# A change to a kernel

A Trainium2 kernel in raw Bass. Each change is traced through the code before it is run; then its result is given, and at the end why.

## The inputs

From the reference program:

~~~python
kernel_name = 'mk_prb_d1_jaxref_r4_d9dd17'
~~~

The reference program's inputs, by name, type and shape:

~~~text
L0_attn_x: float32 [8, 1024, 256]
L0_attn_Wq: float32 [256, 256]
L0_attn_Wk: float32 [128, 256]
L0_attn_Wv: float32 [128, 256]
L0_attn_Wo: float32 [256, 256]
L0_attn_bo: float32 [256]
L0_ffn_weight_q: int8 [256, 256]
L0_ffn_weight_scale: float32 [256]
L0_ffn_bias: float32 [256]
~~~

## The kernel

This version passes the check below. Parts that the changes do not touch are left out, as marked.

~~~python
from contextlib import ExitStack
import numpy as np
import concourse.bass as bass
import concourse.mybir as mybir
from concourse.alu_op_type import AluOpType as ALU
F32 = mybir.dt.float32
BF16 = mybir.dt.bfloat16
I8 = mybir.dt.int8
I32 = mybir.dt.int32
ACT = mybir.ActivationFunctionType
AX_X = mybir.AxisListType.X
P = 128
BATCH, SEQ, EMBED = 8, 1024, 256
HEADS, KV_HEADS, HEAD_DIM = 16, 8, 16
GROUP = HEADS // KV_HEADS
TOKENS = BATCH * SEQ
TILES = TOKENS // P
UNITS = BATCH * KV_HEADS
BLOCKS = SEQ // P
HALF = SEQ // 2
EC = EMBED // P
PARTS = 3
QK_CHUNKS = 3
STRIP = 32
STRIPS = P // STRIP
PAIRS = ((3, 0, 0, 0, 1), (2, 1, 0, 0, 1), (1, 2, 0, 0, 0))
SPLIT_ROWS = sum(p[0] for p in PAIRS) * HEAD_DIM
ALIBI_ROWS = 3 * BLOCKS
ROW_K = SPLIT_ROWS + ALIBI_ROWS
MAX_ROWS = 2
COL_K = ROW_K + MAX_ROWS
V_COLS = 32
MAXIMA = MAX_ROWS * GROUP * BLOCKS
LN_EPS = 1e-5
Q_EPS = 1e-6
Q_MAX = 127.0
ROUND = 12582912.0
SCALE = HEAD_DIM ** -0.5
PREP_AHEAD = 11
X_AHEAD = PREP_AHEAD + 3
NORMED = 3
SCALES = 4
OUT_BEHIND = 9
BANKS = 3
RING = 32
TURN = 32
QUARTER = SEQ // 4
PBUFS = 4
SETS = 4
SLOTS = 2 * BLOCKS
def flags_of(u):
    return dict(
        turns=u + PREP_AHEAD < TILES,
        made=0 < u and u - 1 + PREP_AHEAD < TILES,
        normed=u + 1 + PREP_AHEAD < TILES,
        stats=u + 2 + PREP_AHEAD < TILES,
        prev=u > 0,
        proj=u >= OUT_BEHIND,
        next_x=u + X_AHEAD < TILES,
        next_att=u + 1 >= OUT_BEHIND,
        row_heads=max(0, min(GROUP, UNITS - 1 - u)),
        row_set=u + 3 < UNITS,
        last=u == UNITS - 1,
    )
def ring_places():
    places = {}
    for u in range(UNITS):
        f = flags_of(u)
        for c in range(BLOCKS):
            items = [(u, c, e, h) for e in range(GROUP) for h in range(2)]
            if c == 1:
                items += [(u, "outputs")] * (f["made"] or f["proj"])
                items += [(u, "turns")] * f["turns"] + [(u, "qkv")] * f["made"]
            if c == 5 and not f["last"]:
                items.insert(3, (u, "maxima"))
            for item in items:
                places[item] = len(places)
    return places
PLACE = ring_places()
SET_LOADS = (1 + GROUP) * len(PAIRS) + 1
WHOLE_SET = SET_LOADS + 1
def alibi_rows():
    tok = np.arange(SEQ)
    block, inside = tok // P, tok % P
    onehot = (block[None, :] == np.arange(BLOCKS)[:, None]).astype(np.float64)
    far = np.arange(BLOCKS)[:, None] - block[None, :]
    q = np.stack([2.0 ** -(1 + e) * np.concatenate([onehot, onehot, onehot * inside])
                  for e in range(GROUP)], 1)
    one = np.concatenate([-float(P) * abs(far), np.sign(far) * inside[None, :], -np.sign(far) * 1.0])
    k = np.stack([np.concatenate([4.0 ** -g * one, np.ones((MAX_ROWS, SEQ))])
                  for g in range(KV_HEADS)])
    dist = -abs(np.arange(P)[:, None] - np.arange(P)[None, :]).astype(np.float64)
    d = np.stack([np.concatenate([2.0 ** -(GROUP * g + e + 1) * dist for e in range(GROUP)], 1)
                  for g in range(KV_HEADS)])
    return [a.astype(np.dtype("bfloat16")) for a in (q, k, d)]
def build(nc, x, wqk_t, wv_t, wo_t, w8_t, w_scale, bias_attn, bias_lin, q_alibi, k_alibi, diag,
          eye, parts_dram, att_dram, out):
    ctx = ExitStack()
    with ctx:
        def sb(name, shape, dt=F32):
            return ctx.enter_context(nc.sbuf_tensor(name, shape, dt))
        def sem(name):
            return ctx.enter_context(nc.semaphore(name))
# ... lines 104 to 111 left out
        eye_f = sb("eye_f", [P, P])
        eye_b = sb("eye_b", [P, P], BF16)
        half_pow = sb("half_pow", [P, 1])
        base = sb("base", [P, RING, EMBED])
        stats = sb("stats", [P, 2, 6])
        mean_var = sb("mean_var", [P, 2, 2])
        rstd = sb("rstd", [P, 2, 2])
        xn = sb("xn", [P, NORMED, EMBED])
        amax = sb("amax", [P, 2, 1])
        xscale = sb("xscale", [P, SCALES, 1])
        xinv = sb("xinv", [P, SCALES, 1])
        xround = sb("xround", [P, EMBED])
        xq = sb("xq", [P, 2, EMBED], BF16)
        xn_t = sb("xn_t", [P, 2, EC, P])
        xq_t = sb("xq_t", [P, 2, EC, P], BF16)
# ... lines 127 to 130 left out
        proj = sb("proj", [P, 2, EMBED])
# ... lines 132 to 148 left out
        ps_row = [ctx.enter_context(nc.psum_tensor(f"ps_row{i}", [P, SEQ], F32)) for i in range(2)]
        ps_ring = [ctx.enter_context(nc.psum_tensor(f"ps_ring{i}", [P, HALF], F32))
                   for i in range(BANKS)]
        ps_pv = ctx.enter_context(nc.psum_tensor("ps_pv", [P, HALF], F32))
        early = [(ps_row[i][:, 0:HALF], ps_row[i][:, HALF:SEQ]) for i in range(2)]
        def ring_bank(*item):
            return ps_ring[PLACE[item] % BANKS][:, :]
        def max_turn(bank):
            return bank.bitcast(BF16)[0:MAXIMA, 0:P]
        def xq_turn(bank):
            return bank.bitcast(BF16)[:, 2 * EMBED:3 * EMBED]
        def turned_blocks():
            return pv_turned[:, :].rearrange("p (i k c) -> p i k c", i=2, c=TURN)
        def last_bank(t):
            banks = [ps_row[i][:, h * HALF:(h + 1) * HALF] for i in range(2) for h in range(2)]
            banks += [ps_ring[0], ps_ring[1], ps_pv, ps_ring[2]]
            return banks[t % BLOCKS][:, 0:EMBED]
# ... lines 166 to 170 left out
        w8_ready = sem("w8_ready")
        first_x_loaded = [sem(f"first_x_loaded{i}") for i in range(2)]
        x_loaded = sem("x_loaded")
        stats_ready = sem("stats_ready")
        rstd_ready = sem("rstd_ready")
        xn_ready = sem("xn_ready")
        xscale_ready = sem("xscale_ready")
        xq_ready = sem("xq_ready")
        xn_turned = sem("xn_turned")
        xn_t_ready = sem("xn_t_ready")
        qkv_made = sem("qkv_made")
# ... lines 182 to 187 left out
        xq_turned = sem("xq_turned")
        xq_t_ready = sem("xq_t_ready")
        lin_made = sem("lin_made")
# ... lines 191 to 199 left out
        ring_filled = sem("ring_filled")
        ring_freed = sem("ring_freed")
# ... lines 202 to 217 left out
        CONSTS = 16 * 5
        ALIBI = 16
        def wait(eng, s, value):
            if value > 0:
                eng.wait_ge(s, value)
        def wait_filled(eng, *item):
            eng.wait_ge(ring_filled, PLACE[item] + 1)
        def wait_freed(eng, *item):
            eng.wait_ge(ring_freed, PLACE[item] + 1)
        def wait_xq_turned(eng, t):
            if t >= PREP_AHEAD:
                wait_filled(eng, t - PREP_AHEAD, "turns")
            else:
                wait(eng, xq_turned, t + 1)
        def wait_lin_kept(eng, t):
            u = t - PREP_AHEAD + 1
            if t < PREP_AHEAD:
                wait(eng, lin_scaled, t + 1)
            elif flags_of(u)["proj"]:
                eng.wait_ge(lin_scaled, PREP_AHEAD + u - OUT_BEHIND + 1)
            else:
                wait_freed(eng, u, "outputs")
        def run_units(unit):
            for u in range(UNITS):
                unit(u, flags_of(u))
        def set_count(u, slot, loads):
            return 16 * (WHOLE_SET * ((u - slot) // SETS) + loads)
        def staggered(step):
            for k in range(PREP_AHEAD + 1):
                step(k if k < PREP_AHEAD else None, k - 1 if k else None, k % 2)
        block = ctx.enter_context(nc.Block())
        @block.sync
        def _(sp):
            def load_x(t):
                sp.dma_start(base[:, t % RING, :],
                             x[bass.ds(t * P, P), :]).then_inc(x_loaded, 16)
            def store_parts(t, par):
                wait(sp, low_ready, t + 1)
                sp.dma_start(parts_dram.rearrange("p m (c t) -> p (m c) t", c=QK_CHUNKS)[
                    :, :, bass.ds(t * P, P)],
                    parts[:, par, :, :].rearrange("p m (c n) -> p (m c) n", n=P)).then_inc(
                        parts_stored[par], 16)
            def wait_parts(tiles, par):
                wait(sp, parts_stored[0], 16 * ((tiles + par) // 2))
                wait(sp, parts_stored[1], 16 * ((tiles - par) // 2))
            def load_set(u, slot):
                g, tok = u % KV_HEADS, (u // KV_HEADS) * SEQ
                def rows(dst, chunk, row, pick):
                    at = 0
                    for n, q_part, q_step, k_part, k_step in PAIRS:
                        part, step = (q_part, q_step) if pick == "q" else (k_part, k_step)
                        src = parts_dram[bass.ds(row, HEAD_DIM), part:part + (n if step else 1),
                                         bass.ds(chunk * TOKENS + tok, SEQ)]
                        if not step:
                            src = src.broadcast_to([HEAD_DIM, n, SEQ])
                        sp.dma_start(dst[at:at + n * HEAD_DIM, :], src).then_inc(
                            set_loaded[slot], 16)
                        at += n * HEAD_DIM
                pairs = KV_HEADS // (QK_CHUNKS - 1)
                rows(k_set[:, slot, :], QK_CHUNKS - 1, g * HEAD_DIM, "k")
                for e in range(GROUP):
                    rows(q_set[:, slot, e, :], g // pairs, (g % pairs * GROUP + e) * HEAD_DIM, "q")
                sp.dma_start(k_set[SPLIT_ROWS:COL_K, slot, :],
                             k_alibi[bass.ds(g, 1), :, :].rearrange("a r s -> (a r) s")).then_inc(
                                 set_loaded[slot], 16)
            def place_max(u, slot):
                if u == 0:
                    sp.wait_ge(max_t_ready, 1)
                else:
                    wait_freed(sp, u - 1, "maxima")
                sp.dma_start(q_set[ROW_K:COL_K, slot, :, :].rearrange(
                    "m e (a r) -> m (e a) r", r=P),
                    neg_max_t[:, :]).then_inc(set_loaded[slot], 16)
            def store_att(u):
                wait(sp, att_unit_ready, u + 1)
                for e in range(GROUP):
                    dst = att_dram[bass.ds((u % KV_HEADS * GROUP + e) * HEAD_DIM, HEAD_DIM),
                                   bass.ds(u // KV_HEADS * SEQ, SEQ)]
                    sp.dma_start(dst.rearrange("d (j n) -> j d n", n=QUARTER),
                                 att_unit[e * P // GROUP:(e + 1) * P // GROUP, :]).then_inc(
                                     att_stored, 16)
            def load_att_t(t, par):
                wait(sp, att_stored, 16 * GROUP * (t // BLOCKS + 1) * BLOCKS)
                if t >= 2:
                    wait_filled(sp, t - 2 + OUT_BEHIND, "outputs")
                sp.dma_start(att_t[:, par, :, :], att_dram[:, bass.ds(t * P, P)].rearrange(
                    "(c p) n -> p c n", p=P)).then_inc(att_t_loaded[par], 16)
# ... lines 305 to 315 left out
            for dst, src in ((wscale, w_scale), (bias, bias_attn), (bias2, bias_lin)):
                sp.dma_start(dst[:, :], src.unsqueeze(0).broadcast_to([P, EMBED])).then_inc(
                    consts_loaded, 16)
            sp.dma_start(q_set[SPLIT_ROWS:ROW_K, :, :, :].rearrange("r s e n -> r s (e n)"),
                         q_alibi.rearrange("r e n -> r (e n)").unsqueeze(1).broadcast_to(
                             [ALIBI_ROWS, SETS, GROUP * SEQ])).then_inc(alibi_loaded, 16)
            sp.dma_start(near_bias[:, :, :], diag.rearrange("g p n -> p g n")).then_inc(
                near_loaded, 16)
            def next_x(t):
                wait(sp, x_loaded, 16 * (t - X_AHEAD))
                load_x(t)
            for t in range(BLOCKS):
                store_parts(t, t % 2)
            wait_parts(BLOCKS, 0)
            for u in range(3):
                load_set(u, u)
                store_parts(BLOCKS + u, (BLOCKS + u) % 2)
            place_max(0, 0)
            def unit(u, f):
                if f["next_x"]:
                    next_x(u + X_AHEAD)
                if f["prev"]:
                    store_att(u - 1)
                if f["made"]:
                    store_parts(u - 1 + PREP_AHEAD, (u - 1 + PREP_AHEAD) % 2)
                if not f["last"]:
                    place_max(u + 1, (u + 1) % SETS)
                if f["row_set"]:
                    tiles = min(u + PREP_AHEAD, TILES)
                    wait_parts(tiles, tiles % 2)
                    if u > 0:
                        wait_filled(sp, u - 1, BLOCKS - 1, GROUP - 1, 1)
                    load_set(u + 3, (u + 3) % SETS)
                if f["next_att"]:
                    load_att_t(u + 1 - OUT_BEHIND, (u + 1 - OUT_BEHIND) % 2)
                if f["proj"]:
                    store_out(u - OUT_BEHIND, (u - OUT_BEHIND) % 2)
            def store_out(t, par):
                wait(sp, out_ready, t + 1)
                sp.dma_start(out[bass.ds(t * P, P), :], out_tile[:, par, :]).then_inc(
                    out_stored[par], 16)
# ... lines 357 to 371 left out
        def _(pool):
            pool.memset(half_pow[:, :], -0.5).then_inc(consts_made, 1)
            pool.memset(v_unit[:, :, :, HEAD_DIM + 1:V_COLS], 0.0).then_inc(consts_made, 1)
            pool.memset(v_unit[:, :, :, HEAD_DIM:HEAD_DIM + 1], 1.0).then_inc(consts_made, 1)
            pool.wait_ge(consts_made, 3)
            def find_rstd(t, par):
                wait(pool, stats_ready, 2 * (t + 1))
                wait(pool, xn_ready, t - 1)
                pool.tensor_scalar(rstd[:, par, 0:1], mean_var[:, par, 1:2], LN_EPS, 1.0, ALU.add,
                                   ALU.mult).then_inc(rstd_ready, 1)
                wait(pool, rstd_ready, 2 * t + 1)
                pool.tensor_tensor(rstd[:, par, 1:2], rstd[:, par, 0:1], half_pow[:, :],
                                   ALU.pow).then_inc(rstd_ready, 1)
            def find_low(t, par):
                wait(pool, middle_ready, t + 1)
                pool.tensor_tensor(parts[:, par, 2, :], rest[:, par, :], parts[:, par, 1, :],
                                   ALU.subtract).then_inc(low_ready, 1)
            def add_linear(t, par):
                here = base[:, t % RING, :]
                wait_lin_kept(pool, t)
                pool.tensor_tensor(here, here, bias[:, :], ALU.add).then_inc(base_ready, 1)
                wait(pool, base_ready, 2 * t + 1)
                pool.tensor_tensor(here, here, lin[:, par, :], ALU.add).then_inc(base_ready, 1)
            def gather_v(u, par):
                wait(pool, pv_done, BLOCKS * (u - 1))
                src = v_all[:, bass.ds((u // KV_HEADS) % (RING // BLOCKS) * BLOCKS, BLOCKS),
                            bass.ds(u % KV_HEADS * HEAD_DIM, HEAD_DIM)]
                pool.tensor_copy(v_unit[:, par, :, 0:HEAD_DIM], src).then_inc(v_unit_ready, 1)
# ... lines 400 to 413 left out
                find_rstd(t, t % 2)
            gather_v(0, 0)
            pool.wait_ge(near_ready, 1)
            def weigh_near(u, c):
                wait_freed(pool, u, c, GROUP - 1, 1)
                here = probs[:, c % PBUFS, :, c * P:(c + 1) * P]
                pool.tensor_tensor(here, here, near[:, u % KV_HEADS, :].rearrange(
                    "p (e n) -> p e n", e=GROUP), ALU.mult).then_inc(weighted, 1)
            def split_max(u):
                pool.wait_ge(row_max_found, BLOCKS * GROUP * (u + 1))
                if u >= 2:
                    wait_filled(pool, u - 2, "maxima")
                maxima = row_max[:, u % 2, :, :].rearrange("p e a -> p (e a)")
                pool.tensor_copy(neg_max[:, 0, :], maxima).then_inc(max_split, 1)
                pool.wait_ge(max_split, 2 * u + 1)
                pool.tensor_tensor(neg_max[:, 1, :], maxima, neg_max[:, 0, :],
                                   ALU.subtract).then_inc(max_split, 1)
            def round_scaled(t):
                pool.wait_ge(xscale_ready, 3 * (t + 1))
                pool.wait_ge(xq_ready, 2 * t)
                pool.tensor_scalar(xround[:, :], xn[:, t % NORMED, :], xinv[:, t % SCALES, :],
                                   ROUND, ALU.mult, ALU.add).then_inc(xq_ready, 1)
            def keep_rounded(t):
                pool.wait_ge(xq_ready, 2 * t + 1)
                wait_xq_turned(pool, t - 2)
                pool.tensor_scalar(xq[:, t % 2, :], xround[:, :], -ROUND, Q_MAX, ALU.add,
                                   ALU.min).then_inc(xq_ready, 1)
            def split_high(t):
                wait_freed(pool, t - PREP_AHEAD + 1, "qkv")
                wait(pool, parts_stored[t % 2], 16 * (t // 2))
                pool.tensor_copy(parts[:, t % 2, 0, :], qk[:, t % 2, :]).then_inc(high_ready, 1)
                pool.wait_ge(high_ready, t + 1)
                pool.tensor_tensor(rest[:, t % 2, :], qk[:, t % 2, :], parts[:, t % 2, 0, :],
                                   ALU.subtract).then_inc(rest_ready, 1)
            def split_middle(t):
                pool.wait_ge(rest_ready, t + 1)
                pool.tensor_copy(parts[:, t % 2, 1, :], rest[:, t % 2, :]).then_inc(
                    middle_ready, 1)
                find_low(t, t % 2)
            def weigh_linear(t):
                wait_lin_kept(pool, t)
                pool.tensor_tensor(lin[:, t % 2, :], lin[:, t % 2, :], wscale[:, :],
                                   ALU.mult).then_inc(lin_weighted, 1)
                pool.wait_ge(lin_weighted, t - PREP_AHEAD + 1)
                add_linear(t, t % 2)
            def finish(t):
                wait_freed(pool, t + OUT_BEHIND, "outputs")
                pool.wait_ge(base_ready, 2 * (t + 1))
                wait(pool, out_stored[t % 2], 16 * (t // 2))
                pool.tensor_tensor(out_tile[:, t % 2, :], proj[:, t % 2, :], base[:, t % RING, :],
                                   ALU.add).then_inc(out_ready, 1)
            def unit(u, f):
                t = u + PREP_AHEAD
                for c in range(BLOCKS):
                    weigh_near(u, c)
                    if c == 1 and f["made"]:
                        split_high(t - 1)
                    if c == 2 and f["made"]:
                        split_middle(t - 1)
                    if c == 3 and f["normed"]:
                        round_scaled(t + 1)
                    if c == 3 and not f["last"]:
                        split_max(u + 1)
                    if c == 4 and f["normed"]:
                        keep_rounded(t + 1)
                    if c == 4 and f["proj"]:
                        finish(u - OUT_BEHIND)
                    if c == 5 and f["made"]:
                        weigh_linear(t - 1)
                    if c == 5 and not f["last"]:
                        pool.wait_ge(v_kept, ((u + 1) // KV_HEADS + 1) * BLOCKS)
                        gather_v(u + 1, (u + 1) % 2)
                    if c == 6 and f["stats"]:
                        find_rstd(t + 2, t % 2)
            run_units(unit)
        @block.vector
        def _(dve):
            def x_at(t):
                return base[:, t % RING, :]
            def find_stats(t, par):
                wait(dve, rstd_ready, 2 * (t - 1))
                dve.bn_stats(stats[:, par, :], x_at(t)).then_inc(stats_ready, 1)
                wait(dve, stats_ready, 2 * t + 1)
                dve.bn_aggr(mean_var[:, par, :], stats[:, par, :]).then_inc(stats_ready, 1)
            def normalise(t, par):
                dve.wait_ge(stats_ready, 2 * t + 2)
                dve.wait_ge(rstd_ready, 2 * (t + 1))
                wait(dve, xq_ready, 2 * (t - NORMED + 1))
                wait(dve, xn_turned, t - NORMED + 1)
                dve.tensor_scalar(xn[:, t % NORMED, :], x_at(t), mean_var[:, par, 0:1],
                                  rstd[:, par, 1:2], ALU.subtract, ALU.mult).then_inc(xn_ready, 1)
            def find_largest(t, par):
                dve.wait_ge(xn_ready, t + 1)
                dve.tensor_reduce(amax[:, par, :], xn[:, t % NORMED, :], AX_X, ALU.max,
                                  apply_absolute_value=True).then_inc(xscale_ready, 1)
            def find_scale(t, par):
                dve.wait_ge(xscale_ready, 3 * t + 1)
                if t >= SCALES:
                    wait_lin_kept(dve, t - SCALES)
                dve.tensor_scalar(xscale[:, t % SCALES, :], amax[:, par, :], Q_EPS, 1.0 / Q_MAX, ALU.max,
                                  ALU.mult).then_inc(xscale_ready, 1)
                dve.wait_ge(xscale_ready, 3 * t + 2)
                dve.reciprocal(xinv[:, t % SCALES, :], xscale[:, t % SCALES, :]).then_inc(xscale_ready, 1)
            def quantise(t, par):
                dve.wait_ge(xscale_ready, 3 * (t + 1))
                wait(dve, xq_ready, 2 * t)
                dve.tensor_scalar(xround[:, :], xn[:, t % NORMED, :], xinv[:, t % SCALES, :], ROUND, ALU.mult,
                                  ALU.add).then_inc(xq_ready, 1)
                dve.wait_ge(xq_ready, 2 * t + 1)
                wait(dve, xq_turned, t - 1)
                dve.tensor_scalar(xq[:, par, :], xround[:, :], -ROUND, Q_MAX, ALU.add,
                                  ALU.min).then_inc(xq_ready, 1)
            def find_rest(t, par, bank):
                dve.wait_ge(high_ready, t + 1)
                wait(dve, low_ready, t - 1)
                dve.tensor_tensor(rest[:, par, :], bank[:, 0:QK_CHUNKS * P], parts[:, par, 0, :],
                                  ALU.subtract).then_inc(rest_ready, 1)
# ... lines 531 to 568 left out
            def split_first_max():
# ... lines 570 to 573 left out
                dve.tensor_tensor(neg_max[:, 1, :], maxima, neg_max[:, 0, :],
                                  ALU.subtract).then_inc(max_split, 1)
            t = PREP_AHEAD
            find_stats(t, t % 2)
            normalise(t, t % 2)
            find_largest(t, t % 2)
            find_scale(t, t % 2)
            quantise(t, t % 2)
            find_stats(t + 1, (t + 1) % 2)
            for e in range(GROUP):
                for qb in range(BLOCKS):
# ... lines 585 to 588 left out
            def turn_pv(u):
                dve.wait_ge(pv_done, BLOCKS * (u + 1))
                wait(dve, norm_done, u)
                dve.transpose(pv_turned[:, :], ps_pv[:, :]).then_inc(pv_read, 1)
# ... lines 593 to 608 left out
            def turn_back(u):
                dve.wait_ge(norm_done, u + 1)
                wait(dve, att_stored, 16 * GROUP * u)
                dve.transpose(att_unit[:, :], att_normed[:, :]).then_inc(att_unit_ready, 1)
            def unit(u, f):
                t = u + PREP_AHEAD
                for c in range(BLOCKS):
                    for i in (2 * c, 2 * c + 1):
                        if i < BLOCKS and f["row_heads"] >= 1:
                            reduce_block(u + 1, (u + 1) % 2, 1, i)
                        if i >= BLOCKS and f["row_heads"] >= 2:
                            reduce_block(u + 2, u % 2, 0, i - BLOCKS)
                        if i == 2 and f["prev"]:
                            turn_pv(u - 1)
                    if c == 1 and f["prev"]:
                        find_rsum(u - 1)
                        norm(u - 1)
                    if c == 1 and f["normed"]:
                        normalise(t + 1, (t + 1) % 2)
                        find_largest(t + 1, (t + 1) % 2)
                        find_scale(t + 1, (t + 1) % 2)
                    if c == 1 and f["stats"]:
                        wait(dve, x_loaded, 16 * (t + 2 - X_AHEAD + 1))
                        find_stats(t + 2, t % 2)
                    if c == 1 and f["prev"]:
                        turn_back(u - 1)
# ... lines 635 to 645 left out
        def _(act):
            def keep_xn_t(t, bank):
                act.wait_ge(xn_turned, t + 1)
                wait(act, qkv_made, t - 1)
                act.activation(xn_t[:, t % 2, :, :].rearrange("p c n -> p (c n)"), bank[:, 0:EMBED],
                               ACT.Copy).then_inc(xn_t_ready, 1)
# ... lines 652 to 658 left out
            def find_middle(t, par):
                act.wait_ge(rest_ready, t + 1)
                act.activation(parts[:, par, 1, :], rest[:, par, :], ACT.Copy).then_inc(
                    middle_ready, 1)
            def keep_xq_t(t, bank):
                act.wait_ge(xq_turned, t + 1)
                wait(act, lin_made, t - 1)
                act.activation(xq_t[:, t % 2, :, :].rearrange("p c n -> p (c n)"),
                               bank.bitcast(BF16)[:, 0:EMBED], ACT.Copy).then_inc(xq_t_ready, 1)
# ... lines 668 to 677 left out
            def keep_first_max():
                act.wait_ge(max_turned, 1)
                act.activation(neg_max_t[:, :], max_turn(ps_ring[0][:, :]),
                               ACT.Copy).then_inc(max_t_ready, 1)
# ... lines 682 to 692 left out
            def keep_qkv_whole(u):
                t, bank = u + PREP_AHEAD - 1, ring_bank(u, "qkv")
                wait_filled(act, u, "qkv")
                act.activation(v_all[:, t % RING, :], bank[:, QK_CHUNKS * P:], ACT.Copy).then_inc(
                    v_kept, 1)
                act.wait_ge(low_ready, t - 1)
                act.activation(qk[:, t % 2, :], bank[:, 0:QK_CHUNKS * P], ACT.Copy).then_inc(
                    ring_freed, 1)
            def keep_outputs(u, f):
                bank = ring_bank(u, "outputs")
                wait_filled(act, u, "outputs")
                if f["made"]:
                    t = u + PREP_AHEAD - 1
                    act.wait_ge(base_ready, 2 * (t - 1))
                    act.activation(lin[:, t % 2, :], bank[:, 0:EMBED], ACT.Copy,
                                   scale=xscale[:, t % SCALES, :]).then_inc(
                                       lin_scaled if f["proj"] else ring_freed, 1)
                if f["proj"]:
                    done = u - OUT_BEHIND
                    wait(act, out_ready, done - 1)
                    act.activation(proj[:, done % 2, :], bank[:, EMBED:2 * EMBED],
                                   ACT.Copy).then_inc(ring_freed, 1)
            def keep_turns(u):
                t, bank = u + PREP_AHEAD, ring_bank(u, "turns")
                wait_filled(act, u, "turns")
                act.activation(xn_t[:, t % 2, :, :].rearrange("p c n -> p (c n)"), bank[:, 0:EMBED],
                               ACT.Copy).then_inc(xn_t_ready, 1)
                act.activation(xq_t[:, t % 2, :, :].rearrange("p c n -> p (c n)"), xq_turn(bank),
                               ACT.Copy).then_inc(ring_freed, 1)
            def keep_maxima(u):
                wait_filled(act, u, "maxima")
                act.wait_ge(set_loaded[u % SETS], set_count(u, u % SETS, WHOLE_SET))
                act.activation(neg_max_t[:, :], max_turn(ring_bank(u, "maxima")),
                               ACT.Copy).then_inc(ring_freed, 1)
            def unit(u, f):
                for c in range(BLOCKS):
                    for e in range(GROUP):
                        for h in range(2):
                            if (c, e, h) == (5, 1, 1) and not f["last"]:
                                keep_maxima(u)
                            exps(u, c, e, h)
                    if c == 1:
                        if f["made"] or f["proj"]:
                            keep_outputs(u, f)
                        if f["turns"]:
                            keep_turns(u)
                        if f["made"]:
                            keep_qkv_whole(u)
            act.wait_ge(qkv_made, PREP_AHEAD)
            act.wait_ge(lin_made, PREP_AHEAD)
            run_units(unit)
        @block.tensor
        def _(pe):
# ... lines 746 to 805 left out
            def turn_max(u, bank):
                pe.wait_ge(max_split, 2 * (u + 1))
                return pe.transpose(max_turn(bank), neg_max[:, :, :].rearrange("p m a -> p (m a)"),
                                    eye_b[:, :])
            def wait_row_set(u, slot):
                pe.wait_ge(set_loaded[slot], set_count(u, slot, SET_LOADS))
# ... lines 812 to 824 left out
            def take_bank(*item):
                wait(pe, ring_freed, PLACE[item] - BANKS + 1)
                return ring_bank(*item)
# ... lines 828 to 849 left out
            def qkv_whole(u):
                t, bank = u + PREP_AHEAD - 1, take_bank(u, "qkv")
                pe.wait_ge(xn_t_ready, t + 1)
                for m in range(QK_CHUNKS):
                    for c in range(EC):
                        pe.matmul(bank[:, m * P:(m + 1) * P], wqk[:, c, m * P:(m + 1) * P],
                                  xn_t[:, t % 2, c, :], start=(c == 0), stop=(c == EC - 1))
                for c in range(EC):
                    mm = pe.matmul(bank[:, QK_CHUNKS * P:], xn_t[:, t % 2, c, :], wv[:, c, :],
                                   start=(c == 0), stop=(c == EC - 1))
                mm.then_inc(ring_filled, 1)
            def outputs(u, f):
                bank = take_bank(u, "outputs")
                if f["made"]:
                    t = u + PREP_AHEAD - 1
                    wait_freed(pe, u - 1, "turns")
                    for c in range(EC):
                        mm = pe.matmul(bank[:, 0:EMBED], xq_t[:, t % 2, c, :], w8[:, c, :],
                                       start=(c == 0), stop=(c == EC - 1))
                if f["proj"]:
                    done = u - OUT_BEHIND
                    pe.wait_ge(att_t_loaded[done % 2], 16 * (done // 2 + 1))
                    for c in range(EC):
                        mm = pe.matmul(bank[:, EMBED:2 * EMBED], att_t[:, done % 2, c, :],
                                       wo[:, c, :], start=(c == 0), stop=(c == EC - 1))
                mm.then_inc(ring_filled, 1)
            def turns(u):
                t, bank = u + PREP_AHEAD, take_bank(u, "turns")
                pe.wait_ge(xn_ready, t + 1)
                for c in range(EC):
                    mm = pe.transpose(bank[:, c * P:(c + 1) * P],
                                      xn[:, t % NORMED, c * P:(c + 1) * P], eye_f[:, :])
                mm.then_inc(xn_turned, 1)
                pe.wait_ge(xq_ready, 2 * (t + 1))
                for c in range(EC):
                    mm = pe.transpose(xq_turn(bank)[:, c * P:(c + 1) * P],
                                      xq[:, t % 2, c * P:(c + 1) * P], eye_b[:, :])
                mm.then_inc(ring_filled, 1)
            def unit(u, f):
                for c in range(BLOCKS):
                    if c == 0:
                        pe.wait_ge(set_loaded[u % SETS], set_count(u, u % SETS, WHOLE_SET))
                    col_half(u, c, 0, 0)
                    col_half(u, c, 0, 1)
                    ahead_row_block(u, f, 2 * c)
                    col_half(u, c, 1, 0)
                    if c == 5 and not f["last"]:
                        turn_max(u + 1, take_bank(u, "maxima")).then_inc(ring_filled, 1)
                    if c >= 2:
                        pv_block(u, u % 2, c - 2)
                    elif f["prev"]:
                        pv_block(u - 1, (u - 1) % 2, BLOCKS - 2 + c)
                    col_half(u, c, 1, 1)
                    ahead_row_block(u, f, 2 * c + 1)
                    if c == 1:
                        if f["made"] or f["proj"]:
                            outputs(u, f)
                        if f["turns"]:
                            turns(u)
                        if f["made"]:
                            qkv_whole(u)
            run_units(unit)
# ... lines 912 to 935 left out
def kernel(**inputs):
    import concourse.bacc as bacc
    from concourse.bass_utils import run_bass_kernel_spmd
    def arr(name):
        return np.asarray(inputs[name])
    q_al, k_al, dg = alibi_rows()
    arrays = {
        "x": np.ascontiguousarray(arr("L0_attn_x").reshape(TOKENS, EMBED)),
        "wqk_t": np.ascontiguousarray(
            np.concatenate([arr("L0_attn_Wq"), arr("L0_attn_Wk")], 0).T),
        "wv_t": np.ascontiguousarray(arr("L0_attn_Wv").T),
        "wo_t": np.ascontiguousarray(arr("L0_attn_Wo").T),
# ... lines 948 to 957 left out
    aps = [nc.dram_tensor(n, a.shape, mybir.dt.from_np(a.dtype), kind="ExternalInput").ap()
           for n, a in arrays.items()]
    parts_dram = nc.dram_tensor("parts_dram", (P, PARTS, QK_CHUNKS * TOKENS), BF16).ap()
    att_dram = nc.dram_tensor("att_dram", (EMBED, TOKENS), F32).ap()
    out = nc.dram_tensor("out", (TOKENS, EMBED), F32, kind="ExternalOutput").ap()
    build(nc, *aps, parts_dram, att_dram, out)
    r = run_bass_kernel_spmd(nc, [arrays], core_ids=[0])
    return r.results[0]["out"].reshape(BATCH, SEQ, EMBED)
~~~

## The check

Each version is built for the chip and then run in the instruction-level simulator with its race detector on. The run must end, and the outputs must be finite and agree with the reference within bounds. A version can fail by a data race, a semaphore race, a deadlock, NaN or inf, wrong values, a read of memory that it has not written, or a refusal by the build. The simulator fills memory that was never written with NaN and refuses most reads of bytes that still belong to an earlier tile.

## Change 1, to the kernel above

~~~diff
--- before.py
+++ after.py
@@ -39,6 +39,8 @@
 PREP_AHEAD = 11
 X_AHEAD = PREP_AHEAD + 3
 NORMED = 3
+TOKEN = 4
+MEAN, VAR, RSTD, XINV = range(TOKEN)
 SCALES = 4
 OUT_BEHIND = 9
 BANKS = 3
@@ -50,7 +52,7 @@
 SLOTS = 2 * BLOCKS
 def flags_of(u):
     return dict(
-        turns=u + PREP_AHEAD < TILES,
+        turned=u + PREP_AHEAD < TILES,
         made=0 < u and u - 1 + PREP_AHEAD < TILES,
         normed=u + 1 + PREP_AHEAD < TILES,
         stats=u + 2 + PREP_AHEAD < TILES,
@@ -70,7 +72,7 @@
             items = [(u, c, e, h) for e in range(GROUP) for h in range(2)]
             if c == 1:
                 items += [(u, "outputs")] * (f["made"] or f["proj"])
-                items += [(u, "turns")] * f["turns"] + [(u, "qkv")] * f["made"]
+                items += [(u, "qkv")] * f["made"]
             if c == 5 and not f["last"]:
                 items.insert(3, (u, "maxima"))
             for item in items:
@@ -93,8 +95,8 @@
     d = np.stack([np.concatenate([2.0 ** -(GROUP * g + e + 1) * dist for e in range(GROUP)], 1)
                   for g in range(KV_HEADS)])
     return [a.astype(np.dtype("bfloat16")) for a in (q, k, d)]
-def build(nc, x, wqk_t, wv_t, wo_t, w8_t, w_scale, bias_attn, bias_lin, q_alibi, k_alibi, diag,
-          eye, parts_dram, att_dram, out):
+def build(nc, x, x_t, wqk_t, wv_t, wo_t, w8_t, w_scale, bias_attn, bias_lin, q_alibi, k_alibi, diag,
+          eye, parts_dram, token_dram, att_dram, out):
     ctx = ExitStack()
     with ctx:
         def sb(name, shape, dt=F32):
@@ -114,12 +116,14 @@
         half_pow = sb("half_pow", [P, 1])
         base = sb("base", [P, RING, EMBED])
         stats = sb("stats", [P, 2, 6])
-        mean_var = sb("mean_var", [P, 2, 2])
-        rstd = sb("rstd", [P, 2, 2])
+        token = sb("token", [P, SCALES, TOKEN])
+        token_b = sb("token_b", [P, 2, TOKEN, P])
+        var = sb("var", [P, 2])
         xn = sb("xn", [P, NORMED, EMBED])
         amax = sb("amax", [P, 2, 1])
         xscale = sb("xscale", [P, SCALES, 1])
-        xinv = sb("xinv", [P, SCALES, 1])
+        xt = sb("xt", [P, SCALES, EC, P])
+        xt_step = sb("xt_step", [P, 2, EC, P])
         xround = sb("xround", [P, EMBED])
         xq = sb("xq", [P, 2, EMBED], BF16)
         xn_t = sb("xn_t", [P, 2, EC, P])
@@ -171,6 +175,12 @@
         w8_ready = sem("w8_ready")
         first_x_loaded = [sem(f"first_x_loaded{i}") for i in range(2)]
         x_loaded = sem("x_loaded")
+        xt_loaded = [sem(f"xt_loaded{i}") for i in range(2)]
+        token_stored = sem("token_stored")
+        token_loaded = [sem(f"token_loaded{i}") for i in range(2)]
+        xt_shifted = sem("xt_shifted")
+        xt_scaled = sem("xt_scaled")
+        xt_rounded = sem("xt_rounded")
         stats_ready = sem("stats_ready")
         rstd_ready = sem("rstd_ready")
         xn_ready = sem("xn_ready")
@@ -224,11 +234,6 @@
             eng.wait_ge(ring_filled, PLACE[item] + 1)
         def wait_freed(eng, *item):
             eng.wait_ge(ring_freed, PLACE[item] + 1)
-        def wait_xq_turned(eng, t):
-            if t >= PREP_AHEAD:
-                wait_filled(eng, t - PREP_AHEAD, "turns")
-            else:
-                wait(eng, xq_turned, t + 1)
         def wait_lin_kept(eng, t):
             u = t - PREP_AHEAD + 1
             if t < PREP_AHEAD:
@@ -321,6 +326,24 @@
                              [ALIBI_ROWS, SETS, GROUP * SEQ])).then_inc(alibi_loaded, 16)
             sp.dma_start(near_bias[:, :, :], diag.rearrange("g p n -> p g n")).then_inc(
                 near_loaded, 16)
+            def load_xt(t):
+                if t >= PREP_AHEAD + SCALES:
+                    sp.wait_ge(xt_shifted, t - SCALES - PREP_AHEAD + 1)
+                sp.dma_start(xt[:, t % SCALES, :, :], x_t[:, t * P:(t + 1) * P].rearrange(
+                    "(c p) n -> p c n", p=P)).then_inc(xt_loaded[t % 2], 16)
+            def store_token(t):
+                sp.wait_ge(xscale_ready, 3 * (t + 1))
+                if t >= PREP_AHEAD + 1:
+                    sp.wait_ge(token_stored, 16 * (t - PREP_AHEAD))
+                sp.dma_start(token_dram[t, :, :].rearrange("j n -> n j"),
+                             token[:, t % SCALES, :]).then_inc(token_stored, 16)
+            def load_token(t):
+                sp.wait_ge(token_stored, 16 * (t - PREP_AHEAD + 1))
+                if t >= PREP_AHEAD + 2:
+                    sp.wait_ge(xt_scaled, t - 2 - PREP_AHEAD + 1)
+                sp.dma_start(token_b[:, t % 2, :, :].rearrange("p j n -> p (j n)"),
+                             token_dram[t:t + 1, :, :].rearrange("a j n -> a (j n)").broadcast_to(
+                                 [P, TOKEN * P])).then_inc(token_loaded[t % 2], 16)
             def next_x(t):
                 wait(sp, x_loaded, 16 * (t - X_AHEAD))
                 load_x(t)
@@ -330,12 +353,20 @@
             for u in range(3):
                 load_set(u, u)
                 store_parts(BLOCKS + u, (BLOCKS + u) % 2)
+            for t in (PREP_AHEAD, PREP_AHEAD + 1):
+                load_xt(t)
+            store_token(PREP_AHEAD)
+            load_token(PREP_AHEAD)
             place_max(0, 0)
             def unit(u, f):
                 if f["next_x"]:
                     next_x(u + X_AHEAD)
+                if f["stats"]:
+                    load_xt(u + 2 + PREP_AHEAD)
                 if f["prev"]:
                     store_att(u - 1)
+                if f["normed"]:
+                    store_token(u + 1 + PREP_AHEAD)
                 if f["made"]:
                     store_parts(u - 1 + PREP_AHEAD, (u - 1 + PREP_AHEAD) % 2)
                 if not f["last"]:
@@ -346,6 +377,8 @@
                     if u > 0:
                         wait_filled(sp, u - 1, BLOCKS - 1, GROUP - 1, 1)
                     load_set(u + 3, (u + 3) % SETS)
+                if f["normed"]:
+                    load_token(u + 1 + PREP_AHEAD)
                 if f["next_att"]:
                     load_att_t(u + 1 - OUT_BEHIND, (u + 1 - OUT_BEHIND) % 2)
                 if f["proj"]:
@@ -377,11 +410,11 @@
             def find_rstd(t, par):
                 wait(pool, stats_ready, 2 * (t + 1))
                 wait(pool, xn_ready, t - 1)
-                pool.tensor_scalar(rstd[:, par, 0:1], mean_var[:, par, 1:2], LN_EPS, 1.0, ALU.add,
-                                   ALU.mult).then_inc(rstd_ready, 1)
+                pool.tensor_scalar(var[:, par:par + 1], token[:, t % SCALES, VAR:VAR + 1], LN_EPS,
+                                   1.0, ALU.add, ALU.mult).then_inc(rstd_ready, 1)
                 wait(pool, rstd_ready, 2 * t + 1)
-                pool.tensor_tensor(rstd[:, par, 1:2], rstd[:, par, 0:1], half_pow[:, :],
-                                   ALU.pow).then_inc(rstd_ready, 1)
+                pool.tensor_tensor(token[:, t % SCALES, RSTD:RSTD + 1], var[:, par:par + 1],
+                                   half_pow[:, :], ALU.pow).then_inc(rstd_ready, 1)
             def find_low(t, par):
                 wait(pool, middle_ready, t + 1)
                 pool.tensor_tensor(parts[:, par, 2, :], rest[:, par, :], parts[:, par, 1, :],
@@ -414,6 +447,9 @@
                 find_rstd(t, t % 2)
             gather_v(0, 0)
             pool.wait_ge(near_ready, 1)
+            pool.wait_ge(xq_ready, 2 * PREP_AHEAD)
+            pool.wait_ge(qkv_made, PREP_AHEAD)
+            pool.wait_ge(lin_made, PREP_AHEAD)
             def weigh_near(u, c):
                 wait_freed(pool, u, c, GROUP - 1, 1)
                 here = probs[:, c % PBUFS, :, c * P:(c + 1) * P]
@@ -428,16 +464,38 @@
                 pool.wait_ge(max_split, 2 * u + 1)
                 pool.tensor_tensor(neg_max[:, 1, :], maxima, neg_max[:, 0, :],
                                    ALU.subtract).then_inc(max_split, 1)
-            def round_scaled(t):
-                pool.wait_ge(xscale_ready, 3 * (t + 1))
-                pool.wait_ge(xq_ready, 2 * t)
-                pool.tensor_scalar(xround[:, :], xn[:, t % NORMED, :], xinv[:, t % SCALES, :],
-                                   ROUND, ALU.mult, ALU.add).then_inc(xq_ready, 1)
+            def over_chunks(t, what):
+                return token_b[:, t % 2, what, :].unsqueeze(1).broadcast_to([P, EC, P])
+            def shift_turned(t):
+                n = t - PREP_AHEAD
+                pool.wait_ge(xt_loaded[t % 2], 16 * (n // 2 + 1))
+                pool.wait_ge(token_loaded[t % 2], 16 * (n // 2 + 1))
+                wait(pool, xt_scaled, n)
+                pool.tensor_tensor(xt_step[:, 0, :, :], xt[:, t % SCALES, :, :],
+                                   over_chunks(t, MEAN), ALU.subtract).then_inc(xt_shifted, 1)
+                pool.wait_ge(xt_shifted, n + 1)
+                if n >= 2:
+                    wait_filled(pool, n - 1, "qkv")
+                pool.tensor_tensor(xn_t[:, t % 2, :, :], xt_step[:, 0, :, :],
+                                   over_chunks(t, RSTD), ALU.mult).then_inc(xn_t_ready, 1)
+            def scale_turned(t):
+                pool.wait_ge(xn_t_ready, t + 1)
+                wait(pool, xt_rounded, t - PREP_AHEAD)
+                pool.tensor_tensor(xt_step[:, 1, :, :], xn_t[:, t % 2, :, :],
+                                   over_chunks(t, XINV), ALU.mult).then_inc(xt_scaled, 1)
+            def round_turned(t):
+                pool.wait_ge(xt_scaled, t - PREP_AHEAD + 1)
+                wait(pool, xq_t_ready, t)
+                pool.tensor_scalar(xround[:, :], xt_step[:, 1, :, :].rearrange("p c n -> p (c n)"),
+                                   Q_MAX, ROUND, ALU.min, ALU.add).then_inc(xt_rounded, 1)
             def keep_rounded(t):
-                pool.wait_ge(xq_ready, 2 * t + 1)
-                wait_xq_turned(pool, t - 2)
-                pool.tensor_scalar(xq[:, t % 2, :], xround[:, :], -ROUND, Q_MAX, ALU.add,
-                                   ALU.min).then_inc(xq_ready, 1)
+                n = t - PREP_AHEAD
+                pool.wait_ge(xt_rounded, n + 1)
+                if n >= 2:
+                    wait_filled(pool, n - 1, "outputs")
+                pool.tensor_scalar(xq_t[:, t % 2, :, :].rearrange("p c n -> p (c n)"),
+                                   xround[:, :], -ROUND, -Q_MAX - 1, ALU.add,
+                                   ALU.max).then_inc(xq_t_ready, 1)
             def split_high(t):
                 wait_freed(pool, t - PREP_AHEAD + 1, "qkv")
                 wait(pool, parts_stored[t % 2], 16 * (t // 2))
@@ -466,18 +524,18 @@
                 t = u + PREP_AHEAD
                 for c in range(BLOCKS):
                     weigh_near(u, c)
+                    if c == 0 and f["turned"]:
+                        shift_turned(t)
                     if c == 1 and f["made"]:
                         split_high(t - 1)
                     if c == 2 and f["made"]:
                         split_middle(t - 1)
-                    if c == 3 and f["normed"]:
-                        round_scaled(t + 1)
                     if c == 3 and not f["last"]:
                         split_max(u + 1)
-                    if c == 4 and f["normed"]:
-                        keep_rounded(t + 1)
-                    if c == 4 and f["proj"]:
-                        finish(u - OUT_BEHIND)
+                    if c == 3 and f["turned"]:
+                        scale_turned(t)
+                    if c == 4 and f["turned"]:
+                        round_turned(t)
                     if c == 5 and f["made"]:
                         weigh_linear(t - 1)
                     if c == 5 and not f["last"]:
@@ -485,6 +543,10 @@
                         gather_v(u + 1, (u + 1) % 2)
                     if c == 6 and f["stats"]:
                         find_rstd(t + 2, t % 2)
+                    if c == 6 and f["turned"]:
+                        keep_rounded(t)
+                    if c == 7 and f["proj"]:
+                        finish(u - OUT_BEHIND)
             run_units(unit)
         @block.vector
         def _(dve):
@@ -494,14 +556,18 @@
                 wait(dve, rstd_ready, 2 * (t - 1))
                 dve.bn_stats(stats[:, par, :], x_at(t)).then_inc(stats_ready, 1)
                 wait(dve, stats_ready, 2 * t + 1)
-                dve.bn_aggr(mean_var[:, par, :], stats[:, par, :]).then_inc(stats_ready, 1)
+                if t >= PREP_AHEAD + SCALES:
+                    dve.wait_ge(token_stored, 16 * (t - SCALES - PREP_AHEAD + 1))
+                dve.bn_aggr(token[:, t % SCALES, MEAN:VAR + 1], stats[:, par, :]).then_inc(stats_ready, 1)
             def normalise(t, par):
                 dve.wait_ge(stats_ready, 2 * t + 2)
                 dve.wait_ge(rstd_ready, 2 * (t + 1))
-                wait(dve, xq_ready, 2 * (t - NORMED + 1))
-                wait(dve, xn_turned, t - NORMED + 1)
-                dve.tensor_scalar(xn[:, t % NORMED, :], x_at(t), mean_var[:, par, 0:1],
-                                  rstd[:, par, 1:2], ALU.subtract, ALU.mult).then_inc(xn_ready, 1)
+                wait(dve, xq_ready, 2 * min(t - NORMED + 1, PREP_AHEAD))
+                wait(dve, xn_turned, min(t - NORMED + 1, PREP_AHEAD))
+                dve.tensor_scalar(xn[:, t % NORMED, :], x_at(t),
+                                  token[:, t % SCALES, MEAN:MEAN + 1],
+                                  token[:, t % SCALES, RSTD:RSTD + 1], ALU.subtract,
+                                  ALU.mult).then_inc(xn_ready, 1)
             def find_largest(t, par):
                 dve.wait_ge(xn_ready, t + 1)
                 dve.tensor_reduce(amax[:, par, :], xn[:, t % NORMED, :], AX_X, ALU.max,
@@ -513,11 +579,11 @@
                 dve.tensor_scalar(xscale[:, t % SCALES, :], amax[:, par, :], Q_EPS, 1.0 / Q_MAX, ALU.max,
                                   ALU.mult).then_inc(xscale_ready, 1)
                 dve.wait_ge(xscale_ready, 3 * t + 2)
-                dve.reciprocal(xinv[:, t % SCALES, :], xscale[:, t % SCALES, :]).then_inc(xscale_ready, 1)
+                dve.reciprocal(token[:, t % SCALES, XINV:XINV + 1], xscale[:, t % SCALES, :]).then_inc(xscale_ready, 1)
             def quantise(t, par):
                 dve.wait_ge(xscale_ready, 3 * (t + 1))
                 wait(dve, xq_ready, 2 * t)
-                dve.tensor_scalar(xround[:, :], xn[:, t % NORMED, :], xinv[:, t % SCALES, :], ROUND, ALU.mult,
+                dve.tensor_scalar(xround[:, :], xn[:, t % NORMED, :], token[:, t % SCALES, XINV:XINV + 1], ROUND, ALU.mult,
                                   ALU.add).then_inc(xq_ready, 1)
                 dve.wait_ge(xq_ready, 2 * t + 1)
                 wait(dve, xq_turned, t - 1)
@@ -578,7 +644,6 @@
             normalise(t, t % 2)
             find_largest(t, t % 2)
             find_scale(t, t % 2)
-            quantise(t, t % 2)
             find_stats(t + 1, (t + 1) % 2)
             for e in range(GROUP):
                 for qb in range(BLOCKS):
@@ -712,13 +777,6 @@
                     wait(act, out_ready, done - 1)
                     act.activation(proj[:, done % 2, :], bank[:, EMBED:2 * EMBED],
                                    ACT.Copy).then_inc(ring_freed, 1)
-            def keep_turns(u):
-                t, bank = u + PREP_AHEAD, ring_bank(u, "turns")
-                wait_filled(act, u, "turns")
-                act.activation(xn_t[:, t % 2, :, :].rearrange("p c n -> p (c n)"), bank[:, 0:EMBED],
-                               ACT.Copy).then_inc(xn_t_ready, 1)
-                act.activation(xq_t[:, t % 2, :, :].rearrange("p c n -> p (c n)"), xq_turn(bank),
-                               ACT.Copy).then_inc(ring_freed, 1)
             def keep_maxima(u):
                 wait_filled(act, u, "maxima")
                 act.wait_ge(set_loaded[u % SETS], set_count(u, u % SETS, WHOLE_SET))
@@ -734,8 +792,6 @@
                     if c == 1:
                         if f["made"] or f["proj"]:
                             keep_outputs(u, f)
-                        if f["turns"]:
-                            keep_turns(u)
                         if f["made"]:
                             keep_qkv_whole(u)
             act.wait_ge(qkv_made, PREP_AHEAD)
@@ -862,7 +918,7 @@
                 bank = take_bank(u, "outputs")
                 if f["made"]:
                     t = u + PREP_AHEAD - 1
-                    wait_freed(pe, u - 1, "turns")
+                    pe.wait_ge(xq_t_ready, t + 1)
                     for c in range(EC):
                         mm = pe.matmul(bank[:, 0:EMBED], xq_t[:, t % 2, c, :], w8[:, c, :],
                                        start=(c == 0), stop=(c == EC - 1))
@@ -872,18 +928,6 @@
                     for c in range(EC):
                         mm = pe.matmul(bank[:, EMBED:2 * EMBED], att_t[:, done % 2, c, :],
                                        wo[:, c, :], start=(c == 0), stop=(c == EC - 1))
-                mm.then_inc(ring_filled, 1)
-            def turns(u):
-                t, bank = u + PREP_AHEAD, take_bank(u, "turns")
-                pe.wait_ge(xn_ready, t + 1)
-                for c in range(EC):
-                    mm = pe.transpose(bank[:, c * P:(c + 1) * P],
-                                      xn[:, t % NORMED, c * P:(c + 1) * P], eye_f[:, :])
-                mm.then_inc(xn_turned, 1)
-                pe.wait_ge(xq_ready, 2 * (t + 1))
-                for c in range(EC):
-                    mm = pe.transpose(xq_turn(bank)[:, c * P:(c + 1) * P],
-                                      xq[:, t % 2, c * P:(c + 1) * P], eye_b[:, :])
                 mm.then_inc(ring_filled, 1)
             def unit(u, f):
                 for c in range(BLOCKS):
@@ -904,8 +948,6 @@
                     if c == 1:
                         if f["made"] or f["proj"]:
                             outputs(u, f)
-                        if f["turns"]:
-                            turns(u)
                         if f["made"]:
                             qkv_whole(u)
             run_units(unit)
@@ -941,6 +983,7 @@
     q_al, k_al, dg = alibi_rows()
     arrays = {
         "x": np.ascontiguousarray(arr("L0_attn_x").reshape(TOKENS, EMBED)),
+        "x_t": np.ascontiguousarray(arr("L0_attn_x").reshape(TOKENS, EMBED).T),
         "wqk_t": np.ascontiguousarray(
             np.concatenate([arr("L0_attn_Wq"), arr("L0_attn_Wk")], 0).T),
         "wv_t": np.ascontiguousarray(arr("L0_attn_Wv").T),
@@ -958,8 +1001,9 @@
     aps = [nc.dram_tensor(n, a.shape, mybir.dt.from_np(a.dtype), kind="ExternalInput").ap()
            for n, a in arrays.items()]
     parts_dram = nc.dram_tensor("parts_dram", (P, PARTS, QK_CHUNKS * TOKENS), BF16).ap()
+    token_dram = nc.dram_tensor("token_dram", (TILES, TOKEN, P), F32).ap()
     att_dram = nc.dram_tensor("att_dram", (EMBED, TOKENS), F32).ap()
     out = nc.dram_tensor("out", (TOKENS, EMBED), F32, kind="ExternalOutput").ap()
-    build(nc, *aps, parts_dram, att_dram, out)
+    build(nc, *aps, parts_dram, token_dram, att_dram, out)
     r = run_bass_kernel_spmd(nc, [arrays], core_ids=[0])
     return r.results[0]["out"].reshape(BATCH, SEQ, EMBED)
~~~

### Trace

1. Hunks, in order.
- Constants: `TOKEN = 4`, columns MEAN, VAR, RSTD, XINV. `turns` becomes `turned`, and the ring loses its "turns" items.
- `build`: new operands `x_t` and `token_dram`.
- SBUF: `token` (4 slots), `token_b` (2), `var`, `xt` (4), `xt_step` (2) replace `mean_var`, `rstd`, `xinv`.
- Semaphores: `xt_loaded[2]`, `token_stored`, `token_loaded[2]`, `xt_shifted`, `xt_scaled`, `xt_rounded`. `wait_xq_turned` is removed.
- SP: `load_xt`, `store_token`, `load_token`, with calls in the prologue and units.
- Pool: `find_rstd` on `token`; three entry waits; `shift_turned`, `scale_turned`, `round_turned`, new `keep_rounded`; `finish` moves to c=7.
- DVE: `bn_aggr` and `reciprocal` write `token`; `normalise` gets clamped waits; `quantise(11)` is removed.
- ACT and PE: turns removed; `outputs` waits on `xq_t_ready`.
- Host: `x_t`, `token_dram`.

2. Ring after the removal. `PLACE`, PE's fills and ACT's frees all drop the "turns" item. Order at c=1 is outputs, then qkv, on both engines. Removed waits: `wait_freed(u-1,"turns")` is replaced by `xq_t_ready >= t+1`, and `xn_turned` now stops at 11. `normalise(14)` asks min(12,11)=11, so it does not hang. `xq_ready` stops at 22 with `quantise(10)`, and the clamp gives 2*11=22.

3. Handover of `xn_t`, `xq_t`, `xround`. Could ACT's prologue increments of `xn_t_ready` mix with Pool's? Pool waits `qkv_made >= 11` and `lin_made >= 11`, which need all eleven turned tiles, and `xq_ready >= 22`, after which DVE no longer touches `xround`. Closed.

4. Reuse of `xn_t` and `xq_t`. For t=13, n=2: slot 1 held tile 11, read by qkv and outputs of unit 1; the waits are `wait_filled(pool, 1, "qkv")` and `wait_filled(pool, 1, "outputs")`. For n=0 and 1 the old tiles are 9 and 10, covered by the entry waits. Last trip n=52, t=63: unit 51 is awaited, whose `made` tile is 61. Consumer: `outputs(1)` handles t=11 and needs `xq_t_ready >= 12`, given by Pool at unit 0, c=6. Consistent.

5. `xt_step` and `xround` inside Pool. `xt_step[0]` is overwritten after `xt_scaled >= n`; `xt_step[1]` after `xt_rounded >= n`; `xround` after `xq_t_ready >= t`. Each read-after-write has its own wait. The value clamps to 127 before rounding and to -128 after, which agrees with the old rounding for a row scaled by its largest magnitude. The tensors are fp32 or bf16 in SBUF, so Pool may access them.

6. `token` slots. Does `bn_aggr(15)` overwrite tile 11 while its DMA reads it? It waits `token_stored >= 16*(15-4-11+1) = 16`, tile 11's store. `find_rstd(15)` follows through `stats_ready >= 32`. Stores are serialised: `store_token(12)` waits 16 and `store_token(13)` waits 32, so one store at most is in flight. `find_rstd` also waits `xn_ready >= t-1`, which covers older RSTD reads. Closed.

7. `token_b`. `load_token(13)` waits `token_stored >= 48` and `xt_scaled >= 1`. The latter means `scale_turned(11)` finished, hence the wait on `token_loaded[1] >= 16` has passed before the same semaphore gets new increments. Closed.

8. Does SP's order form a cycle? In unit u, `store_token(u+12)` needs DVE's c=1 work, which needs Pool's `find_rstd(u+12)` of unit u-1. `load_token(u+12)` follows `place_max(u+1)`, which needs maxima of unit u at c=5, and it serves Pool in unit u+1. `load_xt(u+13)` needs only a shift of unit u-2. `store_out` now waits for c=7 of unit u, behind `load_token`; nothing in unit u waits on SP after that. No cycle in the printed lines.

9. `xt` bytes. Slot t%4 is rewritten only after `xt_shifted >= t-14`, for t >= 15. Tile 15 reuses slot 3 after shift 11. Reuse of bytes is safe.

10. `xt_loaded`. Four buffers share two semaphores: does each wait identify its own load? Tiles 11, 13, 15 all increment `xt_loaded[1]`. `load_xt(11)` is in the prologue, and `load_xt(13)` is in SP's unit 0. The guard `if t >= PREP_AHEAD + SCALES` is false for 13. Between them SP waits `xscale_ready`, `token_stored`, `max_t_ready`; `next_x(14)` waits for nothing (value 0). None names `xt_loaded[1]`.

11. Could Pool's wait already be past by then? `shift_turned(11)` comes after `weigh_near(0, 0)`, which needs the exps of unit 0. PE enters unit 0 only with `set_loaded` including `place_max(0, 0)`, and SP then issues `load_xt(13)` with no wait. Nothing orders Pool's `wait_ge(xt_loaded[1], 16)` before load 13's increments. The Trainium skill (DMA: Bandwidth & Descriptors) says a semaphore shared by two DMAs in flight can reach a count before the earlier one landed, and completion is not FIFO per issuing engine.

12. Does the steady state repair this? `load_xt(15)` waits `xt_shifted >= 1`, proving load 11 only. `shift_turned(13)` waits `xt_loaded[1] >= 32`, and 15 raises the same semaphore. At unit u=20, `load_xt(33)` waits `xt_shifted >= 19` (tile 29), while tile 31 shares the semaphore. The even semaphore is shared in the same way by 12 and 14. The last pair, 61 and 63, shares `xt_loaded[1]`.

13. Remaining places. SBUF grows by about 10 KiB per partition; the total cannot be formed from the printed lines. `store_token` writes DRAM with a strided last dim, 512 four-byte runs: slow, and the skill calls it one descriptor per element, far from 65,535. Whether the builder objects is not shown.

14. Weighing. The buffers and consumer waits close. The fault met first is likely the shared wait on `xt_loaded[1]` at Pool's first `shift_turned`. Since different loads raise one semaphore, the forecast is a semaphore race.

Verdict before the run: it fails with a semaphore race (chance of passing: 9 in 100).

### Result

The version was refused by the build.

~~~text
ValueError: Your last dimension for token_dram ap.ap=[[1, 128], [128, 4]] isn't contiguous! This results in O(n) DMAs for 1 element each. Fix or silence with `dma_start(..., allow_slow_non_contiguous=True)` or `with nc.allow_non_contiguous_dma(reason=...)`, which add [1, 1] padding
  line 1007, in kernel: build(nc, *aps, parts_dram, token_dram, att_dram, out)
  line 254, in build: @block.sync
  line 358, in _: store_token(PREP_AHEAD)
  line 338, in store_token: sp.dma_start(token_dram[t, :, :].rearrange("j n -> n j"),
~~~

## Trying a fix

The message names `store_token(PREP_AHEAD)`. `token_dram[t, :, :]` is (TOKEN, P) = (4, 128) in memory, and the added `rearrange("j n -> n j")` gives `[[1, 128], [128, 4]]`: the last dimension, count 4, steps 128 elements, so every element becomes its own transfer. Step 13 saw the stride but left the refusal open. The repair chosen here is to make the last dimension contiguous, not set the offered flag. Storing tokens outermost does that; the broadcast row stays contiguous, and only Pool's view in `over_chunks` steps by TOKEN. No other printed DMA added by the change has a strided last dimension. The build stopped before step 11's wait; load 13 is not ordered after Pool's wait on `xt_loaded[1]`. One semaphore per `xt` slot is supplied as well.

~~~diff
--- before.py
+++ after.py
@@ -118,5 +118,5 @@
         stats = sb("stats", [P, 2, 6])
         token = sb("token", [P, SCALES, TOKEN])
-        token_b = sb("token_b", [P, 2, TOKEN, P])
+        token_b = sb("token_b", [P, 2, P, TOKEN])
         var = sb("var", [P, 2])
         xn = sb("xn", [P, NORMED, EMBED])
@@ -176,5 +176,5 @@
         first_x_loaded = [sem(f"first_x_loaded{i}") for i in range(2)]
         x_loaded = sem("x_loaded")
-        xt_loaded = [sem(f"xt_loaded{i}") for i in range(2)]
+        xt_loaded = [sem(f"xt_loaded{i}") for i in range(SCALES)]
         token_stored = sem("token_stored")
         token_loaded = [sem(f"token_loaded{i}") for i in range(2)]
@@ -331,10 +331,10 @@
                     sp.wait_ge(xt_shifted, t - SCALES - PREP_AHEAD + 1)
                 sp.dma_start(xt[:, t % SCALES, :, :], x_t[:, t * P:(t + 1) * P].rearrange(
-                    "(c p) n -> p c n", p=P)).then_inc(xt_loaded[t % 2], 16)
+                    "(c p) n -> p c n", p=P)).then_inc(xt_loaded[t % SCALES], 16)
             def store_token(t):
                 sp.wait_ge(xscale_ready, 3 * (t + 1))
                 if t >= PREP_AHEAD + 1:
                     sp.wait_ge(token_stored, 16 * (t - PREP_AHEAD))
-                sp.dma_start(token_dram[t, :, :].rearrange("j n -> n j"),
+                sp.dma_start(token_dram[t, :, :],
                              token[:, t % SCALES, :]).then_inc(token_stored, 16)
             def load_token(t):
@@ -342,6 +342,6 @@
                 if t >= PREP_AHEAD + 2:
                     sp.wait_ge(xt_scaled, t - 2 - PREP_AHEAD + 1)
-                sp.dma_start(token_b[:, t % 2, :, :].rearrange("p j n -> p (j n)"),
-                             token_dram[t:t + 1, :, :].rearrange("a j n -> a (j n)").broadcast_to(
+                sp.dma_start(token_b[:, t % 2, :, :].rearrange("p n j -> p (n j)"),
+                             token_dram[t:t + 1, :, :].rearrange("a n j -> a (n j)").broadcast_to(
                                  [P, TOKEN * P])).then_inc(token_loaded[t % 2], 16)
             def next_x(t):
@@ -466,8 +466,8 @@
                                    ALU.subtract).then_inc(max_split, 1)
             def over_chunks(t, what):
-                return token_b[:, t % 2, what, :].unsqueeze(1).broadcast_to([P, EC, P])
+                return token_b[:, t % 2, :, what].unsqueeze(1).broadcast_to([P, EC, P])
             def shift_turned(t):
                 n = t - PREP_AHEAD
-                pool.wait_ge(xt_loaded[t % 2], 16 * (n // 2 + 1))
+                pool.wait_ge(xt_loaded[t % SCALES], 16 * (n // SCALES + 1))
                 pool.wait_ge(token_loaded[t % 2], 16 * (n // 2 + 1))
                 wait(pool, xt_scaled, n)
@@ -1002,5 +1002,5 @@
            for n, a in arrays.items()]
     parts_dram = nc.dram_tensor("parts_dram", (P, PARTS, QK_CHUNKS * TOKENS), BF16).ap()
-    token_dram = nc.dram_tensor("token_dram", (TILES, TOKEN, P), F32).ap()
+    token_dram = nc.dram_tensor("token_dram", (TILES, P, TOKEN), F32).ap()
     att_dram = nc.dram_tensor("att_dram", (EMBED, TOKENS), F32).ap()
     out = nc.dram_tensor("out", (TOKENS, EMBED), F32, kind="ExternalOutput").ap()
~~~

The store now writes rows of four contiguous floats, and the load copies 512 contiguous floats with the same meaning on both sides. Load t+4 waits for shift t, which follows Pool's wait on that slot's semaphore, so each count names one load. SBUF bytes are unchanged by the patch and two semaphores are added. Remaining risks are the SBUF total and semaphore total of the unprinted lines, the stepped broadcast view, and a hidden ordering fault. A pass is more likely than not. Chance of passing: 76 in 100.

The patched version passed the check.

The run confirms that the token layout removes the refusal and that the patched version passes with both repairs together; it was not run on a chip. The patch cures the fault and gives up no order or overlap, only Pool's unit-step view of `token_b`. The run does not prove that the `xt_loaded` repair was needed. The printed lines show no other place to mend; the left-out lines cannot be judged.

## Why change 1 failed

The deciding rule, for a raw Bass kernel like this one, is that a DMA's last dimension may not be strided unless the slow form is explicitly allowed. The build states it, and the Trainium skill's DMA page gives the reason: a strided last dim lowers to one descriptor per element. Before the change `mean_var`, `rstd` and `xinv` stayed in SBUF as per-partition scalars, so no DMA had to transpose them.

On a chip. The build refuses this version, so no program exists and nothing reaches a chip.

The trace in hindsight. Step 13 reached the right line, counted "512 four-byte runs" and noted one descriptor per element, then set it aside: "Whether the builder objects is not shown." It tested the store only against the 65,535 descriptor limit. The skill's advice to rearrange so that the last dim is contiguous made this the place to weigh first. A build refusal also precedes any race, so step 14's ranking of "the fault met first" had the order wrong.

Steps 10 to 12 suspect a second hazard: loads 11 and 13 share `xt_loaded[1]`, and no printed wait orders load 13's increments after Pool's wait. The patched version gives each `xt` slot its own semaphore, so each count names one load. As the result of change 1, step 14's forecast was wrong. The result of change 1 does not show that the skill's rule of one semaphore per in-flight slot requires the split here.

To carry over. When a change adds a DMA, write out the step and count pairs of both its sides, above all after a `rearrange` that swaps dims, and check that the last dim has step 1, or that the slow form is explicitly allowed, before tracing any semaphore. A count of single-element runs is a build question first, even when it is far below the descriptor limit.
